# A change to a kernel

A Trainium2 kernel in raw Bass. Each change is traced through the code before it is run; then its result is given, and at the end why.

## The inputs

From the reference program:

~~~python
kernel_name = 'mk_gnn_preln_d4_gnn_r16_60fa2c'
~~~

The reference program's inputs, by name, type and shape:

~~~text
x: float32 [6250, 16]
src: int32 [206250]
dst: int32 [206250]
edge_attr_16: float32 [206250, 16]
edge_attr_8: float32 [206250, 8]
edge_type_90: int32 [206250]
L0_gnn_W1: float32 [16, 32]
L0_gnn_b1: float32 [32]
L0_gnn_W2: float32 [32, 16]
L0_gnn_b2: float32 [16]
L1_gnn_W_msg: float32 [16, 256]
L1_gnn_b_msg: float32 [256]
L1_gnn_W_attn: float32 [16, 256]
L1_gnn_b_attn: float32 [256]
L2_gnn_Ws: float32 [16, 16]
L2_gnn_Wa: float32 [1, 48]
L2_gnn_weight: float32 [30, 16, 16]
L2_gnn_w_comp: float32 [90, 30]
L3_gnn_root_w: float32 [16, 16]
L3_gnn_root_b: float32 [16]
L3_gnn_edge_w: float32 [8, 256]
L3_gnn_edge_b: float32 [256]
~~~

## The kernel

This version passes the check below. Parts that the changes do not touch are left out, as marked.

~~~python
import concourse.bass as bass
from concourse import mybir
from contextlib import ExitStack
N, E, F = 6250, 206250, 16
P = 125
C = E // P
J = N // P
R = 90
NB = 30
D8 = 8
BL = 50
NBL = C // BL
HALF = (NBL - 1) // 2
B1 = 10
NB1 = C // B1
THIRD = NB1 // 3
GROUPS = (2, 2, 2)
NG3 = len(GROUPS)
AT = sum(GROUPS)
NA = B1 - AT
SUB = 33
SUBW = C // SUB
MAXES = 2 * B1 - 1
CH = F * F
ROW = 3 * CH
AR = 36288
KX = 6 * F + 3
TW = F + 1
K9 = D8 + 1
PW = F * K9
BIG = 1e38
FAR = 1.0e6
EPS = 1e-5
NARROW = ("conv1", "conv2", "rel", "nn")
WIDTH = {"conv1": F, "conv2": F, "rel": 2 * F, "nn": F}
GROW = {"conv1": F, "conv2": F, "rel": TW, "nn": PW}
PICKED = NARROW
Q4 = 4
NODES = 5
NCH = 10
TAIL = ((0, 20), (20, 40), (40, J))
NT = len(TAIL)
QUADS = tuple(tuple((a, min(a + Q4, hi)) for a in range(lo, hi, Q4)) for lo, hi in TAIL)
TRIOS = tuple(tuple((a, min(a + 3, hi)) for a in range(lo, hi, 3)) for lo, hi in TAIL)
NQUAD = tuple(sum(len(t) for t in QUADS[:c]) for c in range(NT + 1))
NTRIO = tuple(sum(len(t) for t in TRIOS[:c]) for c in range(NT + 1))
ROOTS = ("deg", "ln1", *(f"ln2_{c}" for c in range(NT)), *(f"ln3_{n}" for n in range(NCH)),
         *(f"ln4_{c}" for c in range(NT)))
PARTS = 3
LANES = 8
NG = (J + LANES - 1) // LANES
CHUNKS = {"conv1": (4, 3), "conv2": (4, 3), "rel": (3, 3), "nn": (4, 3)}
NQ = {L: sum(c) for L, c in CHUNKS.items()}
XP = {"conv1": 26, "conv2": 28, "rel": 24, "nn": 27}
NP = {L: BL - n for L, n in XP.items()}
TRI = 3
NTRI = XP["nn"] // TRI
NPAIR = XP["rel"] // 2
HC = XP["rel"] // 2
PUTS = {"conv1": 1, "conv2": 1, "rel": 2, "nn": 0}
QW = Q4 * P
FOURTH = ("conv2", "nn")
def acc_slot(L, q):
    return 3 if q == 6 and L in FOURTH else q % 3
def acc_at(L, q):
    return 1536 if acc_slot(L, q) == 3 else 2048 + acc_slot(L, q) * 512
def last_use(L, q):
    if acc_slot(L, q) == 3:
        return q - NQ[L]
    if q >= 3:
        return q - 3
    return q + 3 - NQ[L] if L in FOURTH else NQ[L] - 3 + (q - NQ[L]) % 3 - NQ[L]
def picked_cols(L, q):
    return P * min(Q4, XP[L] - Q4 * q)
def chunk_cols(L, i):
    return sum(picked_cols(L, q) for q in range(sum(CHUNKS[L][:i]), sum(CHUNKS[L][:i + 1])))
def graph_layers(nc, A, out):
    f32, i32, bf16, fp16 = mybir.dt.float32, mybir.dt.int32, mybir.dt.bfloat16, mybir.dt.float16
    ALU, ACT, AX = mybir.AluOpType, mybir.ActivationFunctionType, mybir.AxisListType
    X = AX.X
    ctx = ExitStack()
    with ctx:
        def sb(name, shape, dt=f32):
            return ctx.enter_context(nc.sbuf_tensor(name, shape, dt))
        def dram(name, shape, dt=f32):
            return nc.dram_tensor(name, shape, dt).ap()
        sems = {}
        def S(name):
            if name not in sems:
                sems[name] = ctx.enter_context(nc.semaphore(name))
            return sems[name]
        def pooled(L):
            return NP[L]
        def total(L, key):
            nq = NQ[L]
            codes = 48 if L == "rel" else 32
            return {"g0": 16 * pooled(L) * (HALF + 1), "g1": 16 * pooled(L) * HALF,
                    "r0": 16 * (HALF + 1), "r1": 16 * HALF, "run": NBL, "hg": 16, "hs": 16,
                    "ns0": 16 * (TAIL[0][1] - TAIL[0][0]), "ns1": 16 * (TAIL[1][1] - TAIL[1][0]),
                    "ns2": 16 * (TAIL[2][1] - TAIL[2][0]), "merged": 1, "tt": 1, "cs": 1, "cb": 1,
                    "code0": codes * (HALF + 1), "code1": codes * HALF, "tb": 1,
                    "oh": 2 * NBL, "acc": nq * NBL, "mk": nq * NBL,
                    "sum": nq * NBL, "put": PUTS[L] * NBL}[key]
        def upto(L, key, value):
            return value + sum(total(M, key) for M in NARROW[:NARROW.index(L)])
# ... lines 106 to 127 left out
        ident = sb("ident", [128, 128])
# ... lines 129 to 142 left out
        TB = sb("TB", [P, PARTS, NG * LANES * F], bf16)
# ... lines 144 to 153 left out
        def ar(a, n):
            return arena[0:P, a:a + n]
        SR = ar(22400, 2 * BL * 2 * F)
        EA = ar(25600, 2 * BL * F)
        def one_hots(L, ats):
            return [ar(at, NG * ((chunk_cols(L, i) + 1) // 2)).bitcast(bf16).rearrange("p (g c) -> p g c", g=NG)
                    for i, at in enumerate(ats)]
        def codes(L, ats):
            return [arena[:, at:at + (XP[L] * P + 1) // 2].bitcast(fp16)[:, 0:XP[L] * P] for at in ats]
        def masks(at):
            return arena[:, at:at + 4 * QW].rearrange("p (s c) -> p s c", s=4)
        GC = ar(0, 2 * BL * F).rearrange("p (s t w) -> p s t w", s=2, t=BL)
        GR = ar(0, 2 * NP["rel"] * TW).rearrange("p (s t w) -> p s t w", s=2, t=NP["rel"])
        HW = ar(900, BL * TW).rearrange("p (t w) -> p t w", t=BL)
        HS = ar(1760, 2 * XP["rel"] * TW).rearrange("p (s t w) -> p s t w", s=2, t=XP["rel"])
        TR2 = ar(4940, HC * CH)
        OT = [arena[0:R, at:at + HC * P // 2].bitcast(bf16) for at in (8012, 8762)]
        TI = [arena[:, at:at + XP["rel"] * P // 2].bitcast(fp16) for at in (30100, 31600)]
        GN = ar(0, 2 * NP["nn"] * PW).rearrange("p (s t w) -> p s t w", s=2, t=NP["nn"])
        GB = {"conv1": GC, "conv2": GC, "rel": GR, "nn": GN}
# ... lines 174 to 177 left out
        V = ar(2580, BL * TW)
        MR = V[:, 0:BL * F].rearrange("p (t c) -> p t c", t=BL)
        SC2 = V[:, BL * F:BL * TW]
        TM = ar(8624, XP["nn"] * PW)
        MN = ar(24000, BL * F).rearrange("p (t c) -> p t c", t=BL)
        E9 = ar(12512, 2 * BL * K9).rearrange("p (s t k) -> p s t k", s=2, k=K9)
        OH = {"conv1": one_hots("conv1", (7250, 16000)), "conv2": one_hots("conv2", (7250, 16000)),
              "rel": one_hots("rel", (9520, 14770)), "nn": one_hots("nn", (13412, 26400))}
        PI = {"conv1": codes("conv1", (27200, 28950)), "conv2": codes("conv2", (27200, 28950)),
              "rel": codes("rel", (20020, 25600)), "nn": codes("nn", (20412, 31216))}
        LI = {"conv1": codes("conv1", (30700, 32450)), "conv2": codes("conv2", (30700, 32450)),
              "rel": codes("rel", (27100, 28600)), "nn": codes("nn", (32904, 34592))}
        MK = {"conv1": masks(1600), "conv2": masks(1600), "rel": masks(3440), "nn": masks(6624)}
        o = 0
        XS = ar(o, 3 * B1 * ROW).rearrange("p (s a t c) -> p s a t c", s=3, a=3, t=B1); o += 3 * B1 * ROW
        GH = ar(o, 3 * B1 * F).rearrange("p (s t f) -> p s t f", s=3, t=B1); o += 3 * B1 * F
        XT = arena[0:KX, o:o + 3 * B1 * P // 2].bitcast(bf16).rearrange("p (s c) -> p s c", s=3); o += 3 * B1 * P // 2
        W6 = arena[0:KX, o:o + CH].bitcast(bf16); o += CH
        KR = ar(o, 3 * 2 * B1).rearrange("p (s t k) -> p s t k", s=3, k=2); o += 6 * B1
        neg = ar(o, P); o += P
        DC = ar(o, CH); o += CH
        SC = ar(o, 2 * CH).rearrange("p (a c) -> p a c", a=2); o += 2 * CH
        PB_END = o + 3 * NA * 2 * CH
        PB = ar(o, 3 * NA * 2 * CH).rearrange("p (s t a c) -> p s t a c", s=3, t=NA, a=2)
        CT = arena[:, o:o + 6 * P].rearrange("p (a c) -> p a c", a=6); o += 6 * P
        YT = arena[:, o:o + 6 * 126].rearrange("p (a c) -> p a c", a=6); o += 6 * 126
        FT = arena[:, o:o + 4 * P].rearrange("p (a c) -> p a c", a=4); o += 4 * P
        CB = ar(o, ROW); o += ROW
        HG = ar(o, ROW); o += ROW
        HM = ar(o, 3 * CH).rearrange("p (a c) -> p a c", a=3); o += 3 * CH
        W1F = arena[0:F + 1, o:o + 2 * CH]; o += 2 * CH
        W1R = arena[0:F + 1, o:o + 2 * CH]; o += 2 * CH
        W1B = arena[0:F + 1, o:o + 3 * CH].bitcast(bf16).rearrange("p (a c) -> p a c", a=3); o += 3 * CH
        o = max(o, 32768)
        assert PB_END <= o <= AR, o
        NODE = ar(0, 2 * 5 * ROW).rearrange("p (s j c) -> p s j c", s=2, j=5)
        o = 0
        dsti = ar(o, C).bitcast(i32); o += C
        prevd = ar(o, C).bitcast(i32); o += C
        typi = ar(o, C).bitcast(i32); o += C
        wide = ar(o, J * P); o += J * P
        g2 = ar(o, J * SUB).bitcast(i32); o += J * SUB
        g3 = ar(o, J * SUBW).bitcast(i32); o += J * SUBW
# ... lines 221 to 227 left out
        CQ = 15
# ... lines 229 to 231 left out
        TR = arena[0:P, 16800:16800 + 4 * R * TW].rearrange("p (s c) -> p s c", s=4)
        TP = arena[0:P, 0:J * (PW + F)].rearrange("p (j c) -> p j c", j=J)
        HT32 = arena[0:2 * F, 0:J * P]
        XN = ar(8000, J * 48).bitcast(bf16).rearrange("p (j k) -> p j k", k=6 * F)
        NT6 = arena[0:6 * F, 10500:10500 + J * P // 2].bitcast(bf16)
        WR6 = arena[0:6 * F, 13700:13700 + R * TW // 2].bitcast(bf16)
        WRB = arena[0:F, 14500:14500 + 3 * R * TW // 2].bitcast(bf16).rearrange("p (a c) -> p a c", a=3)
        NS = ar(20000, J * 2 * F)
        nodeT = arena[0:F, 22000:22000 + J * P]
        PS = ctx.enter_context(nc.psum_tensor("PS", [128, 4096], f32))
# ... lines 242 to 258 left out
        def nodes(t):
            return t.rearrange("(p j) f -> p (j f)", p=P)
        def edges(t):
            return t.rearrange("(p c) -> p c", p=P)
        def edges_w(t):
            return t.rearrange("(p c) f -> p (c f)", p=P)
        def flat(t):
            return t.rearrange("p j f -> p (j f)")
        ea16 = edges_w(A["edge_attr_16"])
        ea8 = edges_w(A["edge_attr_8"])
        def blocks(step, half, fori):
            step(0, 0, 0, True)
            step(1, 1, 0, True)
            with fori(1, half) as k:
                step(2 * k, 0, k, False)
                step(2 * k + 1, 1, k, False)
            step(2 * half, 0, half, False)
        def lagged(step, half, fori):
            step(0, 0, 0, True, None)
            step(1, 1, 0, True, (0, 0, 0, True))
            step(2, 0, 1, False, (1, 1, 0, True))
            with fori(1, half - 1) as k:
                step(2 * k + 1, 1, k, False, (2 * k, 0, k, False))
                step(2 * k + 2, 0, k + 1, False, (2 * k + 1, 1, k, False))
            step(2 * half - 1, 1, half - 1, False, (2 * half - 2, 0, half - 1, False))
            step(2 * half, 0, half, False, (2 * half - 1, 1, half - 1, False))
        def wide_dma(eng, to, of, sem):
            for a, b in ((0, 112), (112, P)):
                eng.dma_start(to[a:b], of[a:b]).then_inc(S(sem), 16)
        def triples(step, fori):
            for s in range(3):
                step(s, s, 0, True)
            with fori(1, THIRD) as k:
                for s in range(3):
                    step(3 * k + s, s, k, False)
        block = ctx.enter_context(nc.Block())
        @block.sync
        def _(sp):
# ... lines 297 to 399 left out
            def features(b, s):
                sp.dma_start(XT[:, s, :], d_x6[:, bass.ds(b * (B1 * P), B1 * P)]).then_inc(S(f"soft_x{s}"), 16)
            def flags(b, s):
                sp.dma_start(KR[:, s], edges_w(d_kr)[:, bass.ds(b * (2 * B1), 2 * B1)].rearrange("p (t k) -> p t k", k=2))\
                    .then_inc(S(f"soft_k{s}"), 16)
            def put(b, s, a, t, n):
                wide_dma(sp, edges_w(d_soft[a])[:, bass.ds(b * (B1 * CH) + t * CH, n * CH)],
                         XS[:, s, a, t:t + n, :].rearrange("p t c -> p (t c)"), f"soft_s{s}")
            def store(b, s, done):
                sp.wait_ge(S("soft_sum"), (B1 - 1) * b + B1 // 2)
                put(b, s, 1, 0, B1 // 2)
                put(b, s, 2, 0, B1 // 2)
                put(b, s, 0, 0, B1)
                sp.wait_ge(S("soft_done"), done)
                put(b, s, 1, B1 // 2, B1 // 2)
                put(b, s, 2, B1 // 2, B1 // 2)
            def soft(b, s, k, first, last=False):
                if not last:
                    if not first or s >= 1:
                        sp.wait_ge(S("soft_mm"), NG3 * b)
                    features(b + 2, (s + 2) % 3)
                if not first:
                    sp.wait_ge(S("soft_done"), b - 2)
                flags(b, s)
                if not first or s == 2:
                    store(b - 2, (s + 1) % 3, b - 1)
# ... lines 426 to 455 left out
        def _(gp):
            gp.memset(prevd[0:1, 0:1], -1)
            gp.memset(head_pos[:, :], 0).then_inc(S("pw"), 1)
            gp.iota(qi[:, :], pattern=[[1, J]], base=0, channel_multiplier=J).then_inc(S("iota"), 1)
            gp.memset(ident[:, :], 0.0).then_inc(S("id"), 1)
            gp.wait_ge(S("id"), 1)
            gp.affine_select(out=ident[:, :], in_=ident[:, :], compare_op=ALU.not_equal, fill=1.0,
# ... lines 463 to 465 left out
            def gather(dst, table, index, sem):
                gp.indirect_dma_start(out=dst, out_offset=None, in_=table,
                                      in_offset=bass.IndirectOffsetOnAxis(ap=index, axis=0)).then_inc(S(sem), 16)
            def scatter(table, index, src, sem):
                gp.indirect_dma_start(out=table, out_offset=bass.IndirectOffsetOnAxis(ap=index, axis=0), in_=src,
                                      in_offset=None, bounds_check=table.shape[0] - 1, oob_is_err=False).then_inc(S(sem), 16)
            gp.wait_ge(S("q1"), 1)
            gp.wait_ge(S("d_sub"), 16)
# ... lines 474 to 537 left out
        def _(act):
            def store_runs(L):
                w = WIDTH[L]
                run = edges_w(d_run[L])
                return lambda b, s: act.dma_start(run[:, bass.ds(b * (BL * w), BL * w)],
                                                  SR[:, s * BL * w:(s + 1) * BL * w]).then_inc(S(f"n_r{s}"), 16)
            act.wait_ge(S("l_dst"), 32)
            act.dma_start(first_dst[:, :], edges(A["dst"])[:, 0:1], allow_slow_non_contiguous=True).then_inc(S("l_fd"), 16)
            def root(name, lo=0, hi=J):
                act.wait_ge(S("root_var"), ROOTS.index(name) + 1)
                act.activation(st2[:, lo:hi], st1[:, lo:hi], ACT.Sqrt).then_inc(S("root_std"), 1)
# ... lines 549 to 556 left out
            def put(L, b, s):
                act.wait_ge(S("n_sum"), upto(L, "sum", NQ[L] * (b + 1)))
                act.activation(GC[:, s, NP[L]:BL, :], PS[0:P, 3584:3584 + XP[L] * F].rearrange("p (t f) -> p t f", f=F),
                               ACT.Copy).then_inc(S("n_put"), 1)
            def pooled_rows(b, s, k, first):
                act.wait_ge(S(f"n_g{s}"), upto("rel", f"g{s}", 16 * NP["rel"] * (k + 1)))
                if not (first and s == 0):
                    act.wait_ge(S("n_run"), upto("rel", "run", b))
                act.activation(HW[:, 0:NP["rel"], :], GR[:, s], ACT.Copy).then_inc(S("n_gc"), 1)
            def put_half(b, s, first, c):
                act.wait_ge(S("n_sum"), upto("rel", "sum", NQ["rel"] * b + CHUNKS["rel"][0] * (c + 1)))
                if not first:
                    act.wait_ge(S("n_run"), upto("rel", "run", b - 1))
                act.activation(HS[:, s, c * HC:(c + 1) * HC, :],
                               PS[0:P, 3584 + c * HC * TW:3584 + (c + 1) * HC * TW].rearrange("p (t f) -> p t f", f=TW),
                               ACT.Copy).then_inc(S("n_put"), 1)
            def edge_rows(b, s, k, first):
                act.wait_ge(S(f"ea_{s}"), 16 * (HALF + 1 - s) + 16 * (k + 1))
                if not first:
                    act.wait_ge(S("n_run"), upto("nn", "run", b - 1))
                act.activation(E9[:, s, :, 0:D8], EA[:, s * BL * D8:(s + 1) * BL * D8].rearrange("p (t k) -> p t k", k=D8),
                               ACT.Copy).then_inc(S("n_e9"), 1)
            def x6_out(b, s, k, first, g):
                i = 5 * s + g
                act.wait_ge(S("x6_tr"), 5 * b + g + 1)
                if not first or i >= 2:
                    act.wait_ge(S(f"x6_{i % 2}"), 80 * k + 16 * (i // 2))
                bank = PS[0:KX, (i % 2) * 1024:(i % 2) * 1024 + B1 * 64].bitcast(bf16)\
                    .rearrange("p (t c) -> p t c", t=B1)
                act.activation(X6T[:, i % 2, :].rearrange("p (t c) -> p t c", t=B1), bank[:, :, 0:P],
                               ACT.Copy).then_inc(S("x6_ev"), 1)
                act.wait_ge(S("x6_ev"), 5 * b + g + 1)
                act.dma_start(d_x6[:, bass.ds(b * (BL * P) + g * (B1 * P), B1 * P)], X6T[:, i % 2, :])\
                    .then_inc(S(f"x6_{i % 2}"), 16)
# ... lines 591 to 629 left out
            for n, (a, e) in enumerate(q for t in QUADS for q in t):
                w = (e - a) * P
                act.wait_ge(S("t1"), n + 1)
                act.activation(nodeT[:, a * P:e * P], PS[0:F, (n % 2) * 512:(n % 2) * 512 + w],
                               ACT.Copy).then_inc(S("t1_ev"), 1)
                act.wait_ge(S("hid"), n + 1)
                act.activation(HT32[:, a * P:e * P], PS[0:2 * F, 1024 + (n % 2) * 512:1024 + (n % 2) * 512 + w],
                               ACT.Relu, bias=b1c[:, 0:1]).then_inc(S("hid_ev"), 1)
            picked("conv2")
            for c, (lo, hi) in enumerate(TAIL):
                root(f"ln2_{c}", lo, hi)
            def scaled(b, s, k, t):
                n = t - AT
                act.wait_ge(S("soft_am"), NA * b + n + 1)
                if n == 0:
                    act.wait_ge(S(f"soft_g{s}"), 16 * B1 * (k + 1))
                    if not isinstance(b, int) or b >= 3:
                        act.wait_ge(S("soft_num"), 5 * (b - 2))
                bank = PS[0:P, (4 + n % 2) * 512:(5 + n % 2) * 512].rearrange("p (a i o) -> p i a o", a=2, i=F)
                for i in range(F):
                    ins = act.activation(PB[:, s, n].rearrange("p a (i o) -> p i a o", i=F)[:, i], bank[:, i], ACT.Copy,
                                         scale=GH[:, s, t, i:i + 1])
                ins.then_inc(S("soft_ap"), 1)
            def soft(b, s, k, first, left):
                if left >= 1:
                    for t in range(AT + 1, B1):
                        scaled(b + 1, (s + 1) % 3, k + (s == 2), t)
                for n in range(6):
                    if n == 4 and left >= 2:
                        scaled(b + 2, (s + 2) % 3, k + (s >= 1), AT)
                    act.wait_ge(S("soft_diff"), 6 * b + n + 1)
                    bank = PS[0:P, (6 + n % 2) * 512:(7 + n % 2) * 512]
                    if n < 5:
                        t = B1 - 2 - 2 * n
                        act.activation(XS[:, s, 1, t:t + 2, :], bank.rearrange("p (t c) -> p t c", t=2), ACT.Exp)\
                           .then_inc(S("soft_exp"), 1)
                    else:
                        act.activation(DC, bank[:, 0:CH], ACT.Exp, bias=KR[:, s, 0, 0:1]).then_inc(S("soft_exp"), 1)
            act.wait_ge(S("h_soft"), 1)
            for t in range(AT, B1):
                scaled(0, 0, 0, t)
            scaled(1, 1, 0, AT)
            for s in range(3):
                soft(s, s, 0, True, 2)
            with act.Fori(1, THIRD - 1) as k:
                for s in range(3):
                    soft(3 * k + s, s, k, False, 2)
            for s in range(3):
                soft(NB1 - 3 + s, s, THIRD - 1, False, 2 - s)
            act.wait_ge(S("cd"), 2)
            act.activation(FT[:, :, :], FT[:, :, :], ACT.Exp).then_inc(S("ce"), 1)
            act.wait_ge(S("hd"), 1)
            act.activation(HM[:, 0:2, :], HM[:, 0:2, :], ACT.Exp).then_inc(S("he"), 1)
            for n in range(NCH):
                lo = NODES * n
                root(f"ln3_{n}", lo, lo + NODES)
                act.wait_ge(S("t2"), n + 1)
                bank = PS[0:6 * F, (n % 2) * 512:(n % 2 + 1) * 512].bitcast(bf16).rearrange("p (j c) -> p j c", j=8)
                act.activation(NT6[:, lo * P:(lo + NODES) * P].rearrange("p (j c) -> p j c", c=P), bank[:, 0:NODES, 0:P],
                               ACT.Copy).then_inc(S("t2_ev"), 1)
                for j in range(lo, lo + NODES):
                    if j >= 4:
                        act.wait_ge(S(f"rel_t{j % 4}"), 32 * (j // 4))
                    for m in range(3):
                        act.wait_ge(S("rel_mm"), 3 * j + m + 1)
                        at = 1024 + ((3 * j + m) % 6) * 512
                        act.activation(TR[:, j % 4, m * 510:(m + 1) * 510], PS[0:P, at:at + 510], ACT.Copy)\
                            .then_inc(S("rel_act"), 1)
            picked("rel")
            for c, (lo, hi) in enumerate(TAIL):
                root(f"ln4_{c}", lo, hi)
                for n, (a, e) in enumerate(QUADS[c], NQUAD[c]):
                    act.wait_ge(S("t3"), n + 1)
                    act.activation(nodeT[:, a * P:e * P], PS[0:F, (n % 2) * 512:(n % 2) * 512 + (e - a) * P],
                                   ACT.Copy).then_inc(S("t3_ev"), 1)
                for n, (a, e) in enumerate(TRIOS[c], NTRIO[c]):
                    act.wait_ge(S("nn_mm"), n + 1)
                    at = 1024 + (n % 2) * 512
                    act.activation(TP[:, a:e, :], PS[0:P, at:at + (e - a) * (PW + F)].rearrange("p (j c) -> p j c", j=e - a),
                                   ACT.Copy).then_inc(S("nn_ev"), 1)
                act.wait_ge(S("nn_ev"), NTRIO[c + 1])
                act.activation(tmp2[:, lo:hi, :], TP[:, lo:hi, PW:PW + F], ACT.Copy).then_inc(S("nn_rows"), 1)
            picked("nn")
        @block.tensor
        def _(pe):
# ... lines 715 to 734 left out
            pe.matmul(PS[:, 3584:3585], foldt[:, :], small[0:F, 20:21], start=True, stop=True).then_inc(S("gate_v"), 1)
            pe.transpose(PS[0:NB, 2048:2048 + R], small[0:R, 32:32 + NB], ident[0:R, 0:R]).then_inc(S("wct"), 1)
            pe.wait_ge(S("wct_c"), 1)
            pe.matmul(PS[0:R, 2560:2560 + F * F], small[0:NB, 480:480 + R], small[0:NB, 64:64 + F * F],
# ... lines 739 to 742 left out
            def carries(L, slot):
                w = WIDTH[L]
                pe.wait_ge(S("n_run"), upto(L, "run", NBL))
                tail = SR[:, slot * BL * w:(slot + 1) * BL * w].rearrange("p (t f) -> p t f", f=w)[:, BL - 1, :]
                pe.transpose(PS[0:w, 3072:3072 + P], tail, ident[0:P, 0:P]).then_inc(S("n_tt"), 1)
                pe.wait_ge(S("n_cs"), upto(L, "cs", 1))
                pe.transpose(PS[0:P, 3584:3584 + w], carryT[0:w, 0:P], ident[0:w, 0:w]).then_inc(S("n_cb"), 1)
            def node_transposes(sem, n, a, e):
                if n >= 2:
                    pe.wait_ge(S(sem + "_ev"), n - 1)
                for j in range(a, e):
                    at = (n % 2) * 512 + (j - a) * P
                    ins = pe.transpose(PS[0:F, at:at + P], h[:, j, :], ident[0:P, 0:P])
                ins.then_inc(S(sem), 1)
            def split_tr(b, s, k, first, g):
                i = 5 * s + g
                if g == 0:
                    pe.wait_ge(S("split"), b + 1)
                if not first or i >= 2:
                    pe.wait_ge(S("x6_ev"), 5 * b + g - 1)
                bank = PS[0:KX, (i % 2) * 1024:(i % 2) * 1024 + B1 * 64].bitcast(bf16)\
                    .rearrange("p (t c) -> p t c", t=B1)
                for t in range(B1):
                    ins = pe.transpose(bank[:, t, 0:P], X6[:, g * B1 + t, 0:KX], identb[0:P, 0:P])
                ins.then_inc(S("x6_tr"), 1)
# ... lines 768 to 842 left out
            def hidden_out(c, a, e):
                for j in range(a, e):
                    at = 2048 + c * 512 + (j - TAIL[c][0]) * F
                    ins = pe.matmul(PS[0:P, at:at + F], HT32[:, j * P:(j + 1) * P], w2[:, :], start=True, stop=True)
                if e == TAIL[c][1]:
                    ins.then_inc(S("conv2_in"), 1)
# ... lines 849 to 866 left out
            def products(b, s, k, g):
                if g == 0:
                    pe.wait_ge(S(f"soft_x{s}"), 16 * (k + 1))
                    if not isinstance(b, int) or b > 0:
                        pe.wait_ge(S("soft_prod"), NG3 * b)
                if g == 2:
                    pe.wait_ge(S("soft_prod"), NG3 * b + 1)
                for n in range(GROUPS[g]):
                    bank, t = 2 * (g % 2) + n, 2 * g + n
                    ins = pe.matmul(PS[0:P, bank * 512:(bank + 1) * 512], XT[:, s, t * P:(t + 1) * P],
                                    W6[:, :], start=True, stop=True)
                ins.then_inc(S("soft_mm"), 1)
            def scalable(b, s, k, t):
                n = t - AT
                if n == 0:
                    pe.wait_ge(S(f"soft_x{s}"), 16 * (k + 1))
                if not isinstance(b, int) or NA * b + n >= 2:
                    pe.wait_ge(S("soft_ap"), NA * b + n - 1)
                pe.matmul(PS[0:P, (4 + n % 2) * 512:(5 + n % 2) * 512], XT[:, s, t * P:(t + 1) * P],
                          W6[:, :], start=True, stop=True).then_inc(S("soft_am"), 1)
            def soft(b, s, k, first, left):
                ahead, k1 = (s + 1) % 3, k + (s == 2)
                if left >= 1:
                    for t in range(AT + 2, B1):
                        scalable(b + 1, ahead, k1, t)
                    products(b + 1, ahead, k1, 0)
                    products(b + 1, ahead, k1, 1)
                for n in range(6):
                    if n == 4 and left >= 2:
                        scalable(b + 2, (s + 2) % 3, k + (s >= 1), AT)
                    if n == 4 and left >= 1:
                        products(b + 1, ahead, k1, 2)
                    pe.wait_ge(S("soft_max"), MAXES * b + min(B1 + 1 + 2 * n, MAXES))
                    if not first or 6 * s + n >= 2:
                        pe.wait_ge(S("soft_exp"), 6 * b + n - 1)
                    bank = PS[0:P, (6 + n % 2) * 512:(7 + n % 2) * 512]
                    if n < 5:
                        t = B1 - 2 - 2 * n
                        logits = XS[:, s, 1, t:t + 2, :] if t < AT else PB[:, s, t - AT:t - AT + 2, 0, :]
                        pe.matmul(bank, ident[0:P, 0:P], logits, start=True, stop=False)
                        pe.matmul(bank, neg, XS[:, s, 0, t:t + 2, :], start=False, stop=True).then_inc(S("soft_diff"), 1)
                    else:
                        pe.matmul(bank[:, 0:CH], ident[0:P, 0:P], XS[:, (s + 2) % 3, 0, B1 - 1, :], start=True, stop=False)
                        pe.matmul(bank[:, 0:CH], neg, XS[:, s, 0, 0, :], start=False, stop=True).then_inc(S("soft_diff"), 1)
                if left >= 2:
                    scalable(b + 2, (s + 2) % 3, k + (s >= 1), AT + 1)
            products(0, 0, 0, 0)
            products(0, 0, 0, 1)
            for t in range(AT, B1):
                scalable(0, 0, 0, t)
            products(0, 0, 0, 2)
            for t in (AT, AT + 1):
                scalable(1, 1, 0, t)
            for s in range(3):
                soft(s, s, 0, True, 2)
            with pe.Fori(1, THIRD - 1) as k:
                for s in range(3):
                    soft(3 * k + s, s, k, False, 2)
            for s in range(3):
                soft(NB1 - 3 + s, s, THIRD - 1, False, 2 - s)
            pe.wait_ge(S("soft_done"), NB1)
            for a in range(6):
                ins = pe.transpose(PS[:, (a // 4) * 512 + (a % 4) * 128:(a // 4) * 512 + (a % 4) * 128 + P],
                                   XS[:, 2, a // 2, B1 - 1, (a % 2) * 128:(a % 2 + 1) * 128], ident[0:P, 0:P])
            ins.then_inc(S("ct"), 1)
            pe.wait_ge(S("cc"), 4)
            for a in range(6):
                ins = pe.transpose(PS[0:P, 1024 + a * 128:1024 + (a + 1) * 128], YT[:, a, 0:P], ident[:, :])
            ins.then_inc(S("cbk"), 1)
            pe.wait_ge(S("l_w6"), 16 * 15)
            for n in range(NCH):
                lo = NODES * n
                pe.wait_ge(S("xn"), n + 1)
                bank = PS[0:6 * F, (n % 2) * 512:(n % 2 + 1) * 512].bitcast(bf16).rearrange("p (j c) -> p j c", j=8)
                for j in range(NODES):
                    ins = pe.transpose(bank[:, j, 0:P], XN[:, lo + j, :], identb[0:P, 0:P])
                ins.then_inc(S("t2"), 1)
                pe.wait_ge(S("t2_ev"), n + 1)
# ... lines 945 to 971 left out
        def _(dve):
            v = nc.vector
            count = [0]
            def link(ins):
                count[0] += 1
                ins.then_inc(S("dve"), 1)
                dve.wait_ge(S("dve"), count[0])
            def bc(ap, n):
                return ap.unsqueeze(2).broadcast_to([ap.shape[0], ap.shape[1], n])
            def mid(ap, n):
                return ap.unsqueeze(1).broadcast_to([ap.shape[0], n, ap.shape[1]])
            link(v.memset(ones[:, :], 1.0))
# ... lines 984 to 1041 left out
            link(v.tensor_scalar(has[:, :], qf[:, :], 0.5, None, ALU.is_gt))
            v.tensor_scalar(st1[:, :], qf[:, :], 1.0, None, ALU.add).then_inc(S("root_var"), 1)
            dve.wait_ge(S("root_std"), 1)
            link(v.reciprocal(dinv[:, :], st2[:, :]))
# ... lines 1046 to 1068 left out
            v.tensor_copy(small[0:R, 640:640 + F * F], PS[0:R, 2560:2560 + F * F]).then_inc(S("wrel"), 1)
            v.tensor_scalar(diag[:, :], ident[0:P, 0:P], one_run[:, 0:1], None, ALU.mult).then_inc(S("diag"), 1)
            dve.wait_ge(S("run_p"), 1)
            link(v.tensor_copy(runT[:, :], PS[:, 3072:3072 + P]))
# ... lines 1073 to 1091 left out
            def node_rows(L):
                w = WIDTH[L]
                link(v.memset(carryT[:, 0:1], 0.0))
                dve.wait_ge(S("n_tt"), upto(L, "tt", 1))
                link(v.tensor_copy(small[0:w, 920:920 + P], PS[0:w, 3072:3072 + P]))
                v.tensor_tensor_scan(carryT[0:w, 1:P + 1], runT[0:w, :], small[0:w, 920:920 + P], 0.0,
                                     ALU.mult, ALU.add).then_inc(S("n_cs"), 1)
                dve.wait_ge(S("n_cb"), upto(L, "cb", 1))
                dve.wait_ge(S("n_hg"), upto(L, "hg", 16))
                v.tensor_tensor(headb[:, 0:w], headb[:, 0:w], PS[0:P, 3584:3584 + w], ALU.add).then_inc(S("n_merged"), 1)
            def tail_rows(L, c):
                w, (lo, hi) = WIDTH[L], TAIL[c]
                dve.wait_ge(S(f"n_ns{c}"), upto(L, f"ns{c}", 16 * (hi - lo)))
                ns = NS[:, lo * w:hi * w].rearrange("p (j c) -> p j c", j=hi - lo)
                link(v.tensor_tensor(ns, ns, bc(has[:, lo:hi], w), ALU.mult))
                return ns
# ... lines 1108 to 1114 left out
                def own_link(i):
                    n[0] += 1
                    i.then_inc(own, 1)
                    dve.wait_ge(own, 8 * b + n[0])
# ... lines 1119 to 1130 left out
            def picked(L):
# ... lines 1132 to 1134 left out
                def one_hot(b, s, k, i, lo, hi):
                    if lo == 0 and i == 0:
                        dve.wait_ge(S(f"n_code{s}"), upto(L, f"code{s}", (48 if L == "rel" else 32) * (k + 1)))
                    if lo == 0 and (not isinstance(b, int) or b > 0):
                        dve.wait_ge(S("n_acc"), upto(L, "acc", nq * (b - 1) + sum(CHUNKS[L][:i + 1])))
                    at, n = sum(CHUNKS[L][:i]) * QW, chunk_cols(L, i)
                    for c in range(lo, hi):
                        ins = v.tensor_scalar(OH[L][i][:, c, 0:n], PI[L][s][0:P, at:at + n], lane[0:P, c:c + 1], None, ALU.is_equal)
                    if hi == NG:
                        ins.then_inc(S("n_oh"), 1)
                def mask(b, s, q, start):
                    dve.wait_ge(S("n_acc"), upto(L, "acc", nq * b + q + 1))
                    if last_use(L, q) >= 0:
                        dve.wait_ge(S("n_sum"), upto(L, "sum", nq * b + last_use(L, q) + 1))
                    elif not start:
                        dve.wait_ge(S("n_sum"), upto(L, "sum", nq * (b - 1) + nq + last_use(L, q) + 1))
                    n = picked_cols(L, q)
                    v.scalar_tensor_tensor(MK[L][:, acc_slot(L, q), 0:n], LI[L][s][:, q * QW:q * QW + n], lane[:, NG:NG + 1],
                                           PS[:, acc_at(L, q):acc_at(L, q) + n],
                                           ALU.is_equal, ALU.mult).then_inc(S("n_mk"), 1)
# ... lines 1155 to 1175 left out
                def product(b, s, u):
                    if u == 0:
                        dve.wait_ge(S("n_e9"), b + 1)
                    dve.wait_ge(S("n_sum"), upto(L, "sum", nq * b + (TRI * u + TRI - 1) // Q4 + 1))
                    at = (u % 3) * 512
                    v.tensor_tensor(TM[:, u * TRI * PW:(u + 1) * TRI * PW].rearrange("p (t o k) -> p t o k", t=TRI, k=K9),
                                    PS[0:P, at:at + TRI * PW].rearrange("p (t o k) -> p t o k", t=TRI, k=K9),
                                    E9[:, s, NP[L] + u * TRI:NP[L] + (u + 1) * TRI, :].unsqueeze(2).broadcast_to([P, TRI, F, K9]),
                                    ALU.mult).then_inc(S("n_pr"), 1)
                def picked_messages(b, s):
                    dve.wait_ge(S("n_pr"), NPAIR * NBL + NTRI * (b + 1))
                    v.tensor_reduce(MN[:, NP[L]:BL, :], TM.rearrange("p (t o k) -> p t o k", o=F, k=K9), X, ALU.add)\
                        .then_inc(S("n_dve"), 1)
                def weigh_rows(b, s, k):
                    n, own = NP[L], S("n_dve")
                    dve.wait_ge(S(f"n_g{s}"), upto(L, f"g{s}", 16 * n * (k + 1)))
                    rows = GN[:, s].rearrange("p t (o k) -> p t o k", k=K9)
                    v.tensor_tensor(rows, rows, E9[:, s, 0:n, :].unsqueeze(2).broadcast_to([P, n, F, K9]),
                                    ALU.mult).then_inc(own, 1)
                def pooled_messages(b, s):
                    n, own = NP[L], S("n_dve")
                    dve.wait_ge(own, 12 * NBL + 3 * b + 2)
                    rows = GN[:, s].rearrange("p t (o k) -> p t o k", k=K9)
                    v.tensor_reduce(MN[:, 0:n, :], rows, X, ALU.add).then_inc(own, 1)
                    dve.wait_ge(own, 12 * NBL + 3 * b + 3)
                def type_hot(b, s, c):
                    if c or not isinstance(b, int) or b > 0:
                        dve.wait_ge(S("n_w"), NPAIR * (b - 1) + NPAIR // 2 * (c + 1)) if not isinstance(b, int) or b > 0 else None
                    v.tensor_scalar(OT[c][:, :], TI[s][0:R, c * HC * P:(c + 1) * HC * P], lane[0:R, 0:1], None, ALU.is_equal)\
                        .then_inc(S("n_ot"), 1)
# ... lines 1206 to 1219 left out
                def fold_inputs(b, c):
                    dve.wait_ge(S("n_pr"), NPAIR * b + NPAIR // 2 * (c + 1))
                    at = NP["rel"] + c * HC
                    v.tensor_reduce(HW[:, at:at + HC, 0:F], TR2.rearrange("p (t o i) -> p t o i", o=F, i=F), X, ALU.add)\
                        .then_inc(S("n_dve"), 1)
                def gate(b, s):
                    n, own = NP["rel"], S("n_dve")
                    dve.wait_ge(S("n_gc"), b + 1)
                    v.tensor_tensor(SC2[:, 0:n], HW[:, 0:n, F], gate_e[:, bass.ds(b * BL, n)], ALU.add)
                    v.tensor_tensor(SC2[:, n:BL], HS[:, s, :, F], gate_e[:, bass.ds(b * BL + n, BL - n)], ALU.add).then_inc(own, 1)
                    dve.wait_ge(own, 8 * NBL + 4 * b + 3)
                    v.tensor_tensor(MR, HW[:, :, 0:F], bc(SC2, F), ALU.mult).then_inc(own, 1)
                    dve.wait_ge(own, 8 * NBL + 4 * b + 4)
# ... lines 1233 to 1361 left out
            def aggregate(c):
                lo, hi = TAIL[c]
                ns, hs = tail_rows("conv1", c), h[:, lo:hi, :]
                link(v.tensor_tensor(hs, ns, hs, ALU.add))
                v.tensor_tensor(hs, hs, bc(dinv[:, lo:hi], F), ALU.mult).then_inc(S("agg1"), 1)
            def second_input(c):
                lo, hi = TAIL[c]
                dve.wait_ge(S("conv2_in"), c + 1)
                v.tensor_tensor(h[:, lo:hi, :], PS[0:P, 2048 + c * 512:2048 + c * 512 + (hi - lo) * F]
                                .rearrange("p (j f) -> p j f", f=F), bc(dinv[:, lo:hi], F), ALU.mult).then_inc(S("h_conv2"), 1)
# ... lines 1372 to 1387 left out
            for n in range(3):
                v.tensor_copy(W1B[:, n, :], W1F).then_inc(S("w1_parts"), 1)
                dve.wait_ge(S("w1_parts"), n + 1)
                if n < 2:
                    link(v.tensor_tensor(W1F, W1F, W1B[:, n, :], ALU.subtract))
            v.tensor_scalar(neg, ident[0:P, 0:P], -1.0, None, ALU.mult).then_inc(S("neg"), 1)
            link(v.memset(XS[:, 2, 0, B1 - 1, :], -BIG))
            link(v.memset(XS[:, 2, 1:3, B1 - 1, :], 0.0))
            def maxima(b, s):
                for n in range(MAXES):
# ... lines 1398 to 1401 left out
                    if AT <= n < B1:
                        dve.wait_ge(S("soft_ap"), NA * b + n - AT + 1)
                    if n < B1:
                        logits = XS[:, s, 1, n, :] if n < AT else PB[:, s, n - AT, 0, :]
                        prev = XS[:, s, 0, n - 1, :] if n else XS[:, (s + 2) % 3, 0, B1 - 1, :]
                        v.scalar_tensor_tensor(XS[:, s, 0, n, :], prev, KR[:, s, n, 0:1], logits,
                                               ALU.add, ALU.max).then_inc(S("soft_max"), 1)
                    else:
                        t = MAXES - 1 - n
                        v.scalar_tensor_tensor(XS[:, s, 0, t, :], XS[:, s, 0, t + 1, :], KR[:, s, t + 1, 0:1],
                                               XS[:, s, 0, t, :], ALU.add, ALU.max).then_inc(S("soft_max"), 1)
                    yield
            def product(b, s, g, a):
                n, t, at = GROUPS[g], 2 * g, 2 * (g % 2) * 512
                if a == 0:
                    dve.wait_ge(S("soft_mm"), NG3 * b + g + 1)
                v.tensor_tensor(XS[:, s, 1 + a, t:t + n, :].rearrange("p t (i o) -> p t i o", i=F),
                                PS[0:P, at:at + n * 512].rearrange("p (t a i o) -> p t a i o", a=2, i=F, o=F)[:, :, a],
                                GH[:, s, t:t + n, :].unsqueeze(3).broadcast_to([P, n, F, F]),
                                ALU.mult).then_inc(S("soft_prod" if a else "soft_at"), 1)
            def sums(b, s):
                def weigh(t):
                    dve.wait_ge(S("soft_exp"), 6 * b + (B1 - t) // 2)
                    rows = XS[:, s, 2, t:t + 2, :] if t < AT else PB[:, s, t - AT:t - AT + 2, 1, :]
                    v.tensor_tensor(XS[:, s, 2, t:t + 2, :], rows,
                                    XS[:, s, 1, t:t + 2, :], ALU.mult).then_inc(S("soft_num"), 1)
                weigh(0)
                yield
                dve.wait_ge(S("soft_exp"), 6 * b + 6)
                dve.wait_ge(S("soft_done"), b) if not isinstance(b, int) or b > 0 else None
                v.tensor_tensor(SC, XS[:, (s + 2) % 3, 1:3, B1 - 1, :], mid(DC, 2),
                                ALU.mult).then_inc(S("soft_carry"), 1)
                yield
                for t in range(B1):
                    to = XS[:, s, 1:3, t, :]
                    if t == 0:
                        dve.wait_ge(S("soft_num"), 5 * b + 1)
                        dve.wait_ge(S("soft_carry"), b + 1)
                        ins = v.tensor_tensor(to, to, SC, ALU.add)
                    else:
                        if t % 2 == 0:
                            dve.wait_ge(S("soft_num"), 5 * b + t // 2 + 1)
                        dve.wait_ge(S("soft_sum"), (B1 - 1) * b + t)
                        ins = v.scalar_tensor_tensor(to, XS[:, s, 1:3, t - 1, :], KR[:, s, t, 1:2], to, ALU.mult, ALU.add)
                    ins.then_inc(S("soft_sum") if t < B1 - 1 else S("soft_done"), 1)
                    yield
                    if t % 2 and t < B1 - 1:
                        weigh(t + 1)
                        yield
            def soft(b, s, k, first):
                dve.wait_ge(S(f"soft_g{s}"), 16 * B1 * (k + 1))
                dve.wait_ge(S(f"soft_k{s}"), 16 * (k + 1))
                if not first:
                    dve.wait_ge(S(f"soft_s{s}"), 160 * k)
                old = iter(()) if first and s == 0 else sums(b - 1, (s + 2) % 3)
                new = maxima(b, s)
                product(b, s, 0, 0)
                product(b, s, 0, 1)
                next(new)
                product(b, s, 1, 0)
                next(new)
                product(b, s, 1, 1)
                next(new)
                product(b, s, 2, 0)
                for _ in range(4):
                    next(new)
                    next(old, None)
                next(new)
                product(b, s, 2, 1)
                next(old, None)
                for _ in new:
                    next(old, None)
                for _ in old:
                    pass
            triples(soft, dve.Fori)
            for _ in sums(NB1 - 1, 2):
                pass
            dve.wait_ge(S("ct"), 1)
# ... lines 1480 to 1551 left out
_OUTS = [((N, F), 'float32')]
def kernel(**inputs):
# ... lines 1554 to 1559 left out
    for name in sorted(inputs):
        a = _np.ascontiguousarray(inputs[name])
        arrays[f"in_{name}"] = a
        args[name] = nc.dram_tensor(f"in_{name}", a.shape, _mybir.dt.from_np(a.dtype), kind="ExternalInput").ap()
    out = nc.dram_tensor("out_0", _OUTS[0][0], _mybir.dt.float32, kind="ExternalOutput").ap()
# ... lines 1565 to 1568 left out
~~~

## The check

Each version is built for the chip and then run in the instruction-level simulator with its race detector on. The run must end, and the outputs must be finite and agree with the reference within bounds. A version can fail by a data race, a semaphore race, a deadlock, NaN or inf, wrong values, a read of memory that it has not written, or a refusal by the build. The simulator fills memory that was never written with NaN and refuses most reads of bytes that still belong to an earlier tile.

## Change 1, to the kernel above

~~~diff
--- before.py
+++ after.py
@@ -197,6 +197,7 @@
         neg = ar(o, P); o += P
         DC = ar(o, CH); o += CH
         SC = ar(o, 2 * CH).rearrange("p (a c) -> p a c", a=2); o += 2 * CH
+        DG = ar(o, P); o += P
         PB_END = o + 3 * NA * 2 * CH
         PB = ar(o, 3 * NA * 2 * CH).rearrange("p (s t a c) -> p s t a c", s=3, t=NA, a=2)
         CT = arena[:, o:o + 6 * P].rearrange("p (a c) -> p a c", a=6); o += 6 * P
@@ -208,7 +209,7 @@
         W1F = arena[0:F + 1, o:o + 2 * CH]; o += 2 * CH
         W1R = arena[0:F + 1, o:o + 2 * CH]; o += 2 * CH
         W1B = arena[0:F + 1, o:o + 3 * CH].bitcast(bf16).rearrange("p (a c) -> p a c", a=3); o += 3 * CH
-        o = max(o, 32768)
+        o = max(o, PB_END, 32768)
         assert PB_END <= o <= AR, o
         NODE = ar(0, 2 * 5 * ROW).rearrange("p (s j c) -> p s j c", s=2, j=5)
         o = 0
@@ -650,9 +651,21 @@
                     ins = act.activation(PB[:, s, n].rearrange("p a (i o) -> p i a o", i=F)[:, i], bank[:, i], ACT.Copy,
                                          scale=GH[:, s, t, i:i + 1])
                 ins.then_inc(S("soft_ap"), 1)
+            def last_keep(b, s):
+                act.activation(DG, ident[0:P, 0:P], ACT.Copy, scale=KR[:, s, B1 - 1, 1:2])
+            def last_rows(b, s):
+                act.wait_ge(S("soft_last"), b + 1)
+                act.activation(XS[:, s, 1:3, B1 - 1, :], PS[0:P, 3072:3584].rearrange("p (a c) -> p a c", a=2),
+                               ACT.Copy).then_inc(S("soft_done"), 1)
             def soft(b, s, k, first, left):
                 if left >= 1:
-                    for t in range(AT + 1, B1):
+                    scaled(b + 1, (s + 1) % 3, k + (s == 2), AT + 1)
+                if not first or s == 2:
+                    last_rows(b - 2, (s + 1) % 3)
+                if not first or s >= 1:
+                    last_keep(b - 1, (s + 2) % 3)
+                if left >= 1:
+                    for t in range(AT + 2, B1):
                         scaled(b + 1, (s + 1) % 3, k + (s == 2), t)
                 for n in range(6):
                     if n == 4 and left >= 2:
@@ -676,6 +689,10 @@
                     soft(3 * k + s, s, k, False, 2)
             for s in range(3):
                 soft(NB1 - 3 + s, s, THIRD - 1, False, 2 - s)
+            act.wait_ge(S("soft_last"), NB1 - 1)
+            last_keep(NB1 - 1, 2)
+            last_rows(NB1 - 2, 1)
+            last_rows(NB1 - 1, 2)
             act.wait_ge(S("cd"), 2)
             act.activation(FT[:, :, :], FT[:, :, :], ACT.Exp).then_inc(S("ce"), 1)
             act.wait_ge(S("hd"), 1)
@@ -884,6 +901,12 @@
                     pe.wait_ge(S("soft_ap"), NA * b + n - 1)
                 pe.matmul(PS[0:P, (4 + n % 2) * 512:(5 + n % 2) * 512], XT[:, s, t * P:(t + 1) * P],
                           W6[:, :], start=True, stop=True).then_inc(S("soft_am"), 1)
+            def last_sum(b, s):
+                pe.wait_ge(S("soft_sum"), (B1 - 1) * (b + 1))
+                bank = PS[0:P, 3072:3584].rearrange("p (a c) -> p a c", a=2)
+                pe.matmul(bank, DG, XS[:, s, 1:3, B1 - 2, :], start=True, stop=False)
+                pe.matmul(bank, ident[0:P, 0:P], XS[:, s, 1:3, B1 - 1, :], start=False, stop=True)\
+                    .then_inc(S("soft_last"), 1)
             def soft(b, s, k, first, left):
                 ahead, k1 = (s + 1) % 3, k + (s == 2)
                 if left >= 1:
@@ -899,6 +922,9 @@
                     pe.wait_ge(S("soft_max"), MAXES * b + min(B1 + 1 + 2 * n, MAXES))
                     if not first or 6 * s + n >= 2:
                         pe.wait_ge(S("soft_exp"), 6 * b + n - 1)
+                    if n == 0 and (not first or s == 2):
+                        pe.wait_ge(S("soft_done"), b - 1)
+                        pe.wait_ge(S("soft_carry"), b)
                     bank = PS[0:P, (6 + n % 2) * 512:(7 + n % 2) * 512]
                     if n < 5:
                         t = B1 - 2 - 2 * n
@@ -908,6 +934,9 @@
                     else:
                         pe.matmul(bank[:, 0:CH], ident[0:P, 0:P], XS[:, (s + 2) % 3, 0, B1 - 1, :], start=True, stop=False)
                         pe.matmul(bank[:, 0:CH], neg, XS[:, s, 0, 0, :], start=False, stop=True).then_inc(S("soft_diff"), 1)
+                if not first or s >= 1:
+                    pe.wait_ge(S("soft_exp"), 6 * b + 5)
+                    last_sum(b - 1, (s + 2) % 3)
                 if left >= 2:
                     scalable(b + 2, (s + 2) % 3, k + (s >= 1), AT + 1)
             products(0, 0, 0, 0)
@@ -924,6 +953,9 @@
                     soft(3 * k + s, s, k, False, 2)
             for s in range(3):
                 soft(NB1 - 3 + s, s, THIRD - 1, False, 2 - s)
+            pe.wait_ge(S("soft_done"), NB1 - 1)
+            pe.wait_ge(S("soft_carry"), NB1)
+            last_sum(NB1 - 1, 2)
             pe.wait_ge(S("soft_done"), NB1)
             for a in range(6):
                 ins = pe.transpose(PS[:, (a // 4) * 512 + (a % 4) * 128:(a // 4) * 512 + (a % 4) * 128 + P],
@@ -1428,11 +1460,14 @@
                 weigh(0)
                 yield
                 dve.wait_ge(S("soft_exp"), 6 * b + 6)
-                dve.wait_ge(S("soft_done"), b) if not isinstance(b, int) or b > 0 else None
-                v.tensor_tensor(SC, XS[:, (s + 2) % 3, 1:3, B1 - 1, :], mid(DC, 2),
+                rows = XS[:, (s + 2) % 3, 1:3, B1 - 1, :]
+                if not isinstance(b, int) or b > 0:
+                    dve.wait_ge(S("soft_last"), b)
+                    rows = PS[0:P, 3072:3584].rearrange("p (a c) -> p a c", a=2)
+                v.tensor_tensor(SC, rows, mid(DC, 2),
                                 ALU.mult).then_inc(S("soft_carry"), 1)
                 yield
-                for t in range(B1):
+                for t in range(B1 - 1):
                     to = XS[:, s, 1:3, t, :]
                     if t == 0:
                         dve.wait_ge(S("soft_num"), 5 * b + 1)
@@ -1443,9 +1478,9 @@
                             dve.wait_ge(S("soft_num"), 5 * b + t // 2 + 1)
                         dve.wait_ge(S("soft_sum"), (B1 - 1) * b + t)
                         ins = v.scalar_tensor_tensor(to, XS[:, s, 1:3, t - 1, :], KR[:, s, t, 1:2], to, ALU.mult, ALU.add)
-                    ins.then_inc(S("soft_sum") if t < B1 - 1 else S("soft_done"), 1)
+                    ins.then_inc(S("soft_sum"), 1)
                     yield
-                    if t % 2 and t < B1 - 1:
+                    if t % 2:
                         weigh(t + 1)
                         yield
             def soft(b, s, k, first):
@@ -1463,7 +1498,9 @@
                 product(b, s, 1, 1)
                 next(new)
                 product(b, s, 2, 0)
-                for _ in range(4):
+                next(new)
+                next(new)
+                for _ in range(2):
                     next(new)
                     next(old, None)
                 next(new)
~~~

### Trace

1. Hunks in order.
- Layout: DG (125 words) goes in before PB, and `o` now takes PB_END into its max.
- ACT: `last_keep` writes DG = ident scaled by KR[...,9,1]. `last_rows` copies PS[3072:3584] to XS row 9 and increments soft_done. Both are placed in `soft`, with a tail after the loops.
- PE: `last_sum` does two matmuls into bank 6 and increments soft_last. `n == 0` gains waits on soft_done and soft_carry, and there is a tail.
- DVE: carry reads bank 6 for b > 0, the sum loop stops at t = 8, and two `next(old)` calls are removed.

2. Space, in words.
- XS 23040, GH to 23520, XT to 25395, W6 to 25651, KR to 25711, neg to 25836, DC to 26092, SC to 26604, DG to 26729.
- PB adds 6144, so PB_END = 32873.
- CT starts at 26729 and W1B ends at 32831, so `o` = 32873. In bytes that is 131492 against AR's 145152, and the assert holds.
- PB grows 105 words past 32768. The printed conv codes reach 34075 and the nn codes 36280, so those words were already phase-shared. Placements in the omitted lines are not visible.

3. Operands.
- `last_keep` is an ACTIVATE with a [P,1] scale, the form `scaled` already uses.
- `last_sum` writes 2 x 256 = 512 fp32, exactly one bank.
- The carry has one PSUM input (`rows`) and one SBUF input (`mid(DC, 2)`), which is legal on VectorE.
- DG is diagonal, so its transpose is itself. The result is keep * row8 + row9 for both components, the value that the removed t = 9 step formed. `start=True` then `start=False` makes one group, and no other group is open in bank 6.

4. Is DG written before PE reads it? `last_keep` has no increment.
- In ACT `soft(b)`, `last_keep(b-1)` precedes the exps. PE waits `soft_exp >= 6*b+5`, which is the n = 4 exp of the same block.
- The Trainium skill's TensorE page calls the ACT queue strict FIFO. The increment comes from a later ACT engine instruction, not from a sequencer instruction. The 16 activations of `scaled` are published the same way, by the last one.
- Tail: `last_keep(NB1-1)` precedes `last_rows(NB1-2)`, whose soft_done NB1-1 PE waits for.

5. Can DG be overwritten while in use? `last_keep(b-1)` follows `last_rows(b-2)`, which waits `soft_last >= b-1`, so PE's read in `last_sum(b-2)` is over. For b = 1 nothing has read DG yet. At the tail, `act.wait_ge(S("soft_last"), NB1 - 1)` covers it.

6. Are the row inputs complete?
- `last_sum(b-1)` waits `soft_sum >= 9*b`, the ninth sum (t = 8).
- That sum waited soft_num 5(b-1)+5, which is `weigh(8)`, and `weigh(8)` waited the exp of rows 8 and 9. The weighs are 0, then 2, 4, 6, 8 after t = 1, 3, 5, 7: five per block, as before.

7. Bank 6 reuse. Logits use it at n = 0, 2, 4.
- `last_sum(b-1)` comes after the n = 4 exp has been read out (6b+5).
- In the next `soft(b)`, n = 0 waits soft_done b-1 (ACT has read `last_sum(b-2)`) and soft_carry b (DVE has read it).
- First trips: b = 0 and b = 1 have no earlier `last_sum` before n = 0. For b = 2 the waits are 1 and 2, met by `last_rows(0)` and carries 0 and 1.
- Tail: soft_done NB1-1 and soft_carry NB1. That carry itself waited all 6*NB1 exps.

8. Do ACT and DVE read bank 6 together?
- `last_rows(b-2)` and carry b-1 both start from soft_last b-1, and no printed wait orders them. At the tail they can nearly coincide.
- The skill's PSUM page says that even two reads from different engines on one bank and quadrant collide on silicon.
- Neither access writes the bank, so bytes and values do not depend on the order. Whether the check's detector counts read against read is not shown. This stays open as a risk.

9. Deadlock, middle trip b.
- PE n = 0 needs carry b-1. DVE issues it after maxima n = 6, before the maximum 21*b wait + 11 that PE needs anyway. It waits soft_last b-1, from the end of PE `soft(b-1)`.
- PE also needs `last_rows(b-2)`, which in ACT follows `scaled(b+1, AT+1)`. Its product is PE's final instruction in `soft(b-1)`. The remaining scaled tiles need scalables at the start of PE `soft(b)`, before n = 0.
- `last_sum(b-1)` waits for DVE sums that need only block b-1's exps, while DVE's maxima b need tiles already scaled.
- SP's flags(b) need soft_done b-2, from `last_rows(b-3)` in ACT `soft(b-1)`. That depends on no part of DVE `soft(b)`.
- No cycle appears.

10. Counts. `last_rows` runs for b = 2..NB1-1 (blocks 0..NB1-3) and twice at the tail: NB1 increments, all from ACT. soft_last gets NB1-1 in the loops plus one. soft_sum stays nine per block. Each semaphore has one incrementing engine.

11. Other hazards.
- XS row 9 is written by `last_rows` after PE has read it. SP stores rows 5..9 after soft_done, which through soft_last and soft_sum also covers DVE's rows 5..8. DVE reuses the slot after `soft_s` 160*k.
- KR's slot is reloaded for b+3 after soft_done b+1, later than `last_keep(b)`.
- The old DVE wait on soft_done is replaced by soft_last b.
- SC is rewritten after its t = 0 reader, which the later soft_sum waits cover.
- DC for block b is written after PE has waited soft_carry b.
- Slot 2's initial zeros are read by carry 0, before block 2's exps.
- The tail's slots 1 and 2 for NB1-2 and NB1-1 agree with NB1 = 165.

12. The start of `maxima` and the gather loop are left out, and nothing is inferred from them. Every write-read pair traced has a closing wait. The riskiest new access is bank 6: its rewrites are closed by `pe.wait_ge(S("soft_done"), b - 1)` and `pe.wait_ge(S("soft_carry"), b)`. The unordered ACT and DVE reads of it would fail first, as a bank conflict, if reads are counted. The forecast is a pass, with that reservation.

Verdict before the run: it passes the check (chance of passing: 66 in 100).

### Result

The version failed with a data race.

~~~text
PsumBankConflict: PSUM bank conflict (core 0): Activation READ(PS) and the earlier DVE READ(PS) both use PSUM bank 6, partitions 0-31, and nothing orders them: the earlier instruction is DVE instruction #3008 and engine Activation is only synchronized with DVE instructions through #2996.
Prior Instruction I-28459 : DVE TensorTensor wait:S[soft_last]>=1 out=[dt.float32@arena_set+26092:[[36288, 125], [1, 512]]] in=[dt.float32@PS_set+3072:[[4096, 125], [1, 512]], dt.float32@arena_set+25836:[[36288, 125], [0, 2], [1, 256]]] op=AluOpType.mult  update:S[soft_carry]++1
Current Instruction I-17623 : ACT Activation wait:S[soft_last]>=1 out=[dt.float32@arena_set+4864:[[36288, 125], [2560, 2], [1, 256]]] in=[dt.float32@PS_set+3072:[[4096, 125], [1, 512]], 0, 1, 0] func=ActivationFunctionType.Copy  update:S[soft_done]++1
~~~

## Trying a fix

Step 8 found it: `last_rows(0)` (I-17623) and carry 1 (I-28459, DVE #3008) both start from `soft_last` 1 and read bank 6; Activation knows DVE only through #2996. The repair must order them: ACT waits for the carry's `soft_carry`, since DVE waiting for `soft_done` would restore the removed chain.

~~~diff
--- before.py
+++ after.py
@@ -662,4 +662,5 @@
                     scaled(b + 1, (s + 1) % 3, k + (s == 2), AT + 1)
                 if not first or s == 2:
+                    act.wait_ge(S("soft_carry"), b)
                     last_rows(b - 2, (s + 1) % 3)
                 if not first or s >= 1:
@@ -692,4 +693,5 @@
             act.wait_ge(S("soft_last"), NB1 - 1)
             last_keep(NB1 - 1, 2)
+            act.wait_ge(S("soft_carry"), NB1)
             last_rows(NB1 - 2, 1)
             last_rows(NB1 - 1, 2)
~~~

Carry b-1 raises `soft_carry` to b, so each `last_rows(b-2)` now follows the other reader of its bank; the tail waits for NB1, the final count. Deadlock is the new risk, but carry b-1 needs only `soft_last` b-1, exps and scaled tiles from ACT's earlier blocks, and PE already waits for it at `n == 0`. The larger remaining doubt is a later fault that this one hid, such as PB's 105 words past 32768. Chance of passing: 85 in 100.

The patched version passed the check.

The run confirms that ACT's wait for `soft_carry` removes the conflict without a deadlock; the patched version was not run on a chip. It cures the fault: the two reads of bank 6 no longer overlap, and that overlap is given up. The forecast's "needs only" is false: DVE's program order also puts the waits on `soft_g`, `soft_k`, `soft_s` and `soft_mm` 3b+3 before carry b-1, and the lines left out at the start of `maxima` may add others. The tail's wait was not tested alone.

## Why change 1 failed

The rule behind it is in the Trainium skill's PSUM page: two engines on one bank and quadrant at the same time conflict, reads against reads included; the check reports such a pair when, as its message says, nothing orders them. Before the change the carry came from `XS[:, (s + 2) % 3, 1:3, B1 - 1, :]` in SBUF, so no such pair existed. On trn2 that page measures error 1004 and mostly wrong data in colliding readers; a run on a chip is at risk whenever the reads overlap.

The trace in hindsight. Step 8 found the exact pair and noted that "no printed wait orders them", then leaned on "bytes and values do not depend on the order". That holds only while the two reads do not overlap. It also left open whether the detector counts reads, although the page it cited includes them and the check runs with its race detector on. Both `soft_last` waits were printed, so the fault was certain enough to forecast a failure. Step 12 named these reads as the first thing to fail and still forecast a pass; its claim that "Every write-read pair traced has a closing wait" does not cover two reads.

Two numbers were false. Step 9's "21*b wait + 11" should be 19*b + 11, since `MAXES = 2 * B1 - 1` is 19. Step 2's conv codes "reach 34075" holds for conv1; conv2 has 28 columns and reaches 32450 + 1750 = 34200. Neither changes its step's conclusion.

Two orderings were also misstated. Step 9's sums "need only block b-1's exps" is too narrow: the t = 0 sum also waits for carry b-1, and so for `soft_last` b-1, and the sums stand behind DVE's other waits in `soft(b)`. Step 11's "after PE has waited soft_carry b" fails for b = 1, where the condition `not first or s == 2` skips that wait; there PE's wait for all of block 1's maxima, which DVE issues in part after carry 0, protects DC. Both conclusions stand.

To carry over. When a change lets two engines access one PSUM bank in the same 32-partition quadrant, even if both only read and even at different columns, look for a wait or a chain of waits that orders the two accesses. One producer semaphore that releases both, or a later writer that waits for both, does not separate them.
